# Dispatch buffer of the sparse expert stage: region size, zero padding after each expert's rows, and the row table for spare slots

A Trainium2 kernel in Tile, reviewed for correctness before it was run.

## The reference

~~~python
import numpy as np
import jax
import jax.numpy as jnp
def _softmax(x, axis=-1):
    return jax.nn.softmax(x, axis=axis)
def _gelu(x):
    return jax.nn.gelu(x, approximate=True)
def _silu(x):
    return jax.nn.silu(x)
def _sigmoid(x):
    return jax.nn.sigmoid(x)
def _layernorm(x, axis=-1, eps=1e-05):
    m = jnp.mean(x, axis=axis, keepdims=True)
    v = jnp.var(x, axis=axis, keepdims=True)
    return (x - m) / jnp.sqrt(v + eps)
def _scatter_add(tgt, idx, src, axis=0):
    return tgt.at[idx].add(src)
def _segment_sum(src, seg, n):
    return jax.ops.segment_sum(src, seg, n)
kernel_name = 'mk_adaln_ffn_d2_seqx_r8_8a9123'
def setup_inputs(seed: int=0):
    np.random.seed(seed)
    _w = jnp.asarray
    def _rec_inputs():
        import jax
        import jax.numpy as jnp
        _rk = jax.random.key(seed)
        x = -7.109e-05 + 0.9999 * jax.random.normal(jax.random.fold_in(_rk, 1), (128, 32, 256), jnp.float32)
        _lenS = 32 - jax.random.randint(jax.random.fold_in(_rk, 7), (128,), 0, max(1, 32 // 4) + 1, jnp.int32)
        _lenS2 = 32 - jax.random.randint(jax.random.fold_in(_rk, 8), (128,), 0, max(1, 32 // 4) + 1, jnp.int32)
        itok_B_0_6 = jax.random.randint(jax.random.fold_in(_rk, 11), (128,), 0, 7, jnp.int32)
        itok_B_1_198 = jax.random.randint(jax.random.fold_in(_rk, 12), (128,), 1, 199, jnp.int32)
        return (x, itok_B_0_6, itok_B_1_198)
    x, itok_B_0_6, itok_B_1_198 = _rec_inputs()
    def _L0_cond_setup():
        import jax, jax.numpy as jnp
        import numpy as np
        B, T, D_IN, D_OUT = (16, 256, 256, 256)
        N_ADAPTERS, RANK = (8, 16)
        key = jax.random.key(seed)
        k_x, k_w, k_a, k_b, k_s, k_idx = jax.random.split(key, 6)
        x = jax.random.normal(k_x, (B, T, D_IN), dtype=jnp.float32)
        W = jax.random.normal(k_w, (D_OUT, D_IN), dtype=jnp.float32) * (1.0 / np.sqrt(D_IN))
        A = jax.random.normal(k_a, (N_ADAPTERS, RANK, D_IN), dtype=jnp.float32) * 0.02
        Bm = jax.random.normal(k_b, (N_ADAPTERS, D_OUT, RANK), dtype=jnp.float32) * 0.02
        scalings = jnp.ones((N_ADAPTERS,), dtype=jnp.float32)
        adapter_idx = jax.random.randint(k_idx, (B,), 0, N_ADAPTERS, dtype=jnp.int32)
        return {'x': x, 'W': W, 'A': A, 'Bm': Bm, 'scalings': scalings, 'adapter_idx': adapter_idx}
    _L0_cond_all = _L0_cond_setup()
    _L0_cond_in = {k: v for k, v in _L0_cond_all.items() if k in ('W', 'A', 'Bm', 'scalings')}
    del _L0_cond_all
    def _L0_ffn_setup():
        import jax, jax.numpy as jnp
        import numpy as np
        TOP_K = 2
        NUM_EXPERTS = 8
        ROUTE_SCALE = 1.0
        key = jax.random.key(seed)
        ks = jax.random.split(key, 8)
        bs, slen, dim, hidden, E = (4, 128, 256, 128, NUM_EXPERTS)
        s = 0.02
        return {'x': jax.random.normal(ks[0], (bs, slen, dim), jnp.float32), 'gate_w': jax.random.normal(ks[1], (E, dim), jnp.float32) * s, 'w1': jax.random.normal(ks[2], (E, hidden, dim), jnp.float32) * s, 'w2': jax.random.normal(ks[3], (E, dim, hidden), jnp.float32) * s, 'w3': jax.random.normal(ks[4], (E, hidden, dim), jnp.float32) * s, 'ws1': jax.random.normal(ks[5], (hidden, dim), jnp.float32) * s, 'ws2': jax.random.normal(ks[6], (dim, hidden), jnp.float32) * s, 'ws3': jax.random.normal(ks[7], (hidden, dim), jnp.float32) * s}
    _L0_ffn_all = _L0_ffn_setup()
    _L0_ffn_in = {k: v for k, v in _L0_ffn_all.items() if k in ('gate_w', 'w1', 'w2', 'w3', 'ws1', 'ws2', 'ws3')}
    del _L0_ffn_all
    def _L1_cond_setup():
        import jax, jax.numpy as jnp
        import numpy as np
        B, C, T = (128, 32, 256)
        S, D = (200, 32)
        key = jax.random.key(seed)
        k1, k2, k3 = jax.random.split(key, 3)
        x = jax.random.normal(k1, (B, C, T), dtype=jnp.float32)
        conditions = jax.random.randint(k2, (B,), 0, S, dtype=jnp.int64)
        weights = jax.random.normal(k3, (S, C, D), dtype=jnp.float32) / jnp.sqrt(jnp.float32(C))
        return {'x': x, 'conditions': conditions, 'weights': weights}
    _L1_cond_all = _L1_cond_setup()
    _L1_cond_in = {k: v for k, v in _L1_cond_all.items() if k in ('weights',)}
    del _L1_cond_all
    def _L1_ffn_setup():
        import jax, jax.numpy as jnp
        import numpy as np
        ACT_BITS = 8
        HIDDEN = 256
        INTERMEDIATE = 512
        EPS = 1e-05
        def fwht(x):
            shape = x.shape
            n = shape[-1]
            x = x.reshape(-1, n)
            h = 1
            while h < n:
                x = x.reshape(-1, n // (2 * h), 2, h)
                a, b = (x[:, :, 0, :], x[:, :, 1, :])
                x = jnp.stack((a + b, a - b), axis=2).reshape(-1, n)
                h *= 2
            return (x * (1.0 / np.sqrt(n))).reshape(shape)
        def _ste(x, q):
            return x + jax.lax.stop_gradient(q - x)
        def act_quant(x, bits):
            qb = float(2 ** (bits - 1) - 1)
            scale = qb / jnp.clip(jnp.max(jnp.abs(x), axis=-1, keepdims=True), EPS, None)
            q = jnp.clip(jnp.round(x * scale), -qb, qb) / scale
            return _ste(x, q)
        def weight_quant(w):
            scale = jnp.clip(jnp.mean(jnp.abs(w)), EPS, None)
            q = jnp.clip(jnp.round(w / scale), -1.0, 1.0) * scale
            return _ste(w, q)
        def hbitlinear(x, w, bits):
            xq = act_quant(fwht(x), bits)
            wq = weight_quant(w)
            return jnp.einsum('bsd,fd->bsf', xq, wq)
        key = jax.random.key(seed)
        k1, k2, k3 = jax.random.split(key, 3)
        hidden_states = jax.random.normal(k1, (4, 512, HIDDEN), dtype=jnp.float32)
        w_up = jax.random.normal(k2, (INTERMEDIATE, HIDDEN), dtype=jnp.float32) * 0.02
        w_down = jax.random.normal(k3, (HIDDEN, INTERMEDIATE), dtype=jnp.float32) * 0.02
        return {'hidden_states': hidden_states, 'w_up': w_up, 'w_down': w_down}
    _L1_ffn_all = _L1_ffn_setup()
    _L1_ffn_in = {k: v for k, v in _L1_ffn_all.items() if k in ('w_up', 'w_down')}
    del _L1_ffn_all
    return {'x': x, 'itok_B_0_6': itok_B_0_6, 'itok_B_1_198': itok_B_1_198, 'L0_cond_W': _L0_cond_in['W'], 'L0_cond_A': _L0_cond_in['A'], 'L0_cond_Bm': _L0_cond_in['Bm'], 'L0_cond_scalings': _L0_cond_in['scalings'], 'L0_ffn_gate_w': _L0_ffn_in['gate_w'], 'L0_ffn_w1': _L0_ffn_in['w1'], 'L0_ffn_w2': _L0_ffn_in['w2'], 'L0_ffn_w3': _L0_ffn_in['w3'], 'L0_ffn_ws1': _L0_ffn_in['ws1'], 'L0_ffn_ws2': _L0_ffn_in['ws2'], 'L0_ffn_ws3': _L0_ffn_in['ws3'], 'L1_cond_weights': _L1_cond_in['weights'], 'L1_ffn_w_up': _L1_ffn_in['w_up'], 'L1_ffn_w_down': _L1_ffn_in['w_down']}
def reference(x, itok_B_0_6, itok_B_1_198, L0_cond_W, L0_cond_A, L0_cond_Bm, L0_cond_scalings, L0_ffn_gate_w, L0_ffn_w1, L0_ffn_w2, L0_ffn_w3, L0_ffn_ws1, L0_ffn_ws2, L0_ffn_ws3, L1_cond_weights, L1_ffn_w_up, L1_ffn_w_down):
    import jax
    import jax.numpy as jnp
    def _L0_cond_ref(x, W, A, Bm, scalings, adapter_idx):
        import jax, jax.numpy as jnp
        import numpy as np
        B, T, D_IN, D_OUT = (16, 256, 256, 256)
        N_ADAPTERS, RANK = (8, 16)
        H = jnp.einsum('btd,od->bto', x, W)
        A_b = A[adapter_idx]
        B_b = Bm[adapter_idx]
        s_b = scalings[adapter_idx]
        xa = jnp.einsum('btd,brd->btr', x, A_b)
        delta = jnp.einsum('btr,bor->bto', xa, B_b)
        delta = jax.lax.stop_gradient(delta * s_b[:, None, None])
        return H + delta
    def _L0_ffn_ref(x, gate_w, w1, w2, w3, ws1, ws2, ws3):
        import jax, jax.numpy as jnp
        import numpy as np
        TOP_K = 2
        NUM_EXPERTS = 8
        ROUTE_SCALE = 1.0
        bs, slen, dim = x.shape
        xf = x.reshape(-1, dim)
        logits = (xf @ gate_w.T).astype(jnp.float32)
        scores = jax.nn.sigmoid(logits)
        top_scores, sel_idx = jax.lax.top_k(scores, TOP_K)
        top_scores = top_scores * ROUTE_SCALE
        routed = jnp.zeros_like(xf)
        for k in range(TOP_K):
            xs = xf * top_scores[:, k][:, None]
            h1 = jnp.einsum('td,ehd->teh', xs, w1)
            h3 = jnp.einsum('td,ehd->teh', xs, w3)
            h = jax.nn.silu(h1) * h3
            onehot = jax.nn.one_hot(sel_idx[:, k], NUM_EXPERTS, dtype=h.dtype)
            routed = routed + jnp.einsum('teh,te,edh->td', h, onehot, w2)
        shared = jax.nn.silu(xf @ ws1.T) * (xf @ ws3.T) @ ws2.T
        out = (shared + routed).reshape(bs, slen, dim)
        return out
    def _L1_cond_ref(x, conditions, weights):
        import jax, jax.numpy as jnp
        import numpy as np
        B, C, T = (128, 32, 256)
        S, D = (200, 32)
        w = weights[conditions]
        return jnp.einsum('bct,bcd->bdt', x, w)
    def _L1_ffn_ref(hidden_states, w_up, w_down):
        import jax, jax.numpy as jnp
        import numpy as np
        ACT_BITS = 8
        HIDDEN = 256
        INTERMEDIATE = 512
        EPS = 1e-05
        def fwht(x):
            shape = x.shape
            n = shape[-1]
            x = x.reshape(-1, n)
            h = 1
            while h < n:
                x = x.reshape(-1, n // (2 * h), 2, h)
                a, b = (x[:, :, 0, :], x[:, :, 1, :])
                x = jnp.stack((a + b, a - b), axis=2).reshape(-1, n)
                h *= 2
            return (x * (1.0 / np.sqrt(n))).reshape(shape)
        def _ste(x, q):
            return x + jax.lax.stop_gradient(q - x)
        def act_quant(x, bits):
            qb = float(2 ** (bits - 1) - 1)
            scale = qb / jnp.clip(jnp.max(jnp.abs(x), axis=-1, keepdims=True), EPS, None)
            q = jnp.clip(jnp.round(x * scale), -qb, qb) / scale
            return _ste(x, q)
        def weight_quant(w):
            scale = jnp.clip(jnp.mean(jnp.abs(w)), EPS, None)
            q = jnp.clip(jnp.round(w / scale), -1.0, 1.0) * scale
            return _ste(w, q)
        def hbitlinear(x, w, bits):
            xq = act_quant(fwht(x), bits)
            wq = weight_quant(w)
            return jnp.einsum('bsd,fd->bsf', xq, wq)
        h = hbitlinear(hidden_states, w_up, ACT_BITS)
        h = jnp.square(jax.nn.relu(h))
        return hbitlinear(h, w_down, ACT_BITS)
    x = x + _L0_ffn_ref(_L0_cond_ref(x, L0_cond_W, L0_cond_A, L0_cond_Bm, L0_cond_scalings, itok_B_0_6), L0_ffn_gate_w, L0_ffn_w1, L0_ffn_w2, L0_ffn_w3, L0_ffn_ws1, L0_ffn_ws2, L0_ffn_ws3)
    x = x + _L1_ffn_ref(_L1_cond_ref(x, itok_B_1_198, L1_cond_weights), L1_ffn_w_up, L1_ffn_w_down)
    return x
_drawn_inputs = setup_inputs
def setup_inputs(seed=0):
    import zlib
    import numpy as np
    out = dict(_drawn_inputs(seed))
    spreads = {'L0_cond_scalings': (1.0, 0.2)}
    factors = {}
    for name, (base, spread) in spreads.items():
        noise = np.random.default_rng([zlib.crc32(name.encode()), seed]).standard_normal(out[name].shape)
        drawn = base * np.exp(spread * noise) if base else spread * noise
        out[name] = jnp.asarray(drawn.astype(out[name].dtype))
    for name, factor in factors.items():
        out[name] = (out[name] * factor).astype(out[name].dtype)
    return out
~~~

## The kernel before

This version produced NaN or inf:

~~~text
NonfiniteError: xs_84 has 20328 nan elements, 60.15625%
~~~

~~~python
from contextlib import ExitStack
import concourse.bass as bass
import concourse.tile as tile
from concourse import mybir
from concourse._compat import with_exitstack
F32 = mybir.dt.float32
BF16 = mybir.dt.bfloat16
I32 = mybir.dt.int32
AF = mybir.ActivationFunctionType
ALU = mybir.AluOpType
AX = mybir.AxisListType
P = 128
D = 256
B, T = 128, 32
NT = B * T // P
GT = 4
NG = NT // GT
GB = GT * P // T
E = 8
FF = 512
EPS = 1e-5
QB = 127.0
MAGIC = 12582912.0
NSLOT = 72
REG = B * T
ROW = D + E
WCOL = 3 * D
C_ID, C_H, C_HS, C_TRI, C_E16, C_N16, C_C32 = 0, 128, 256, 640, 704, 712, 713
C_U, C_EREG, C_EW, C_EI, C_I, NCONST = 714, 842, 850, 858, 866, 866 + NSLOT
@with_exitstack
def tile_kernel(
    ctx: ExitStack,
    tc: tile.TileContext,
    x: bass.AP,
    idx0: bass.AP,
    idx1: bass.AP,
    W: bass.AP,
    A: bass.AP,
    Bm: bass.AP,
    scal: bass.AP,
    gate_w: bass.AP,
    w1: bass.AP,
    w2: bass.AP,
    w3: bass.AP,
    ws1: bass.AP,
    ws2: bass.AP,
    ws3: bass.AP,
    cw: bass.AP,
    w_up: bass.AP,
    w_down: bass.AP,
    consts: bass.AP,
    out: bass.AP,
):
    nc = tc.nc
    PSUM = bass.MemoryType.PSUM
    xt = x.rearrange("b t d -> (b t) d").rearrange("(g n p) d -> g p n d", p=P, n=GT)
    ot = out.rearrange("b t d -> (b t) d").rearrange("(g n p) d -> g p n d", p=P, n=2)
    cpool = ctx.enter_context(tc.tile_pool(name="cpool", bufs=1))
    small = ctx.enter_context(tc.tile_pool(name="small", bufs=3))
    turn = [0]
    def evac(dst, src):
        turn[0] += 1
        if turn[0] % 2:
            nc.vector.tensor_copy(dst, src)
        else:
            nc.scalar.copy(dst, src)
    cst = cpool.tile([P, NCONST], F32, name="cst")
    nc.sync.dma_start(cst, consts)
    ident = cst[:, C_ID : C_ID + P]
    had = cst[:, C_H : C_H + P]
    had256 = [cst[:, C_HS : C_HS + D], cst[:, C_HS + P : C_HS + P + D]]
    tri = cst[:, C_TRI : C_TRI + 64].rearrange("p (e j) -> p e j", j=E)
    xg = [cpool.tile([P, GT, D], F32, name=f"x{g}") for g in range(NG)]
    bd = cpool.tile([P, NT, P], F32, name="bd")
    wg = cpool.tile([P, NT, T], F32, name="wg")
    upT = cpool.tile([P, 2, FF], BF16, name="upT")
    dnT = cpool.tile([P, 4, D], BF16, name="dnT")
    ones = cpool.tile([P, P], F32, name="ones")
    magic = cpool.tile([P, 1], F32, name="magic")
    kq = cpool.tile([P, 2], F32, name="kq")
    dest = cpool.tile([P, NG, 2, GT], I32, name="dest")
    slot = cpool.tile([P, NG, 2, GT], I32, name="slot")
    nc.gpsimd.memset(ones, 1.0)
    nc.gpsimd.memset(magic, MAGIC)
    dram = ctx.enter_context(tc.tile_pool(name="dram", bufs=1, space=bass.MemoryType.DRAM))
    xs = dram.tile([E * REG, ROW], F32, name="xs")
    ys = dram.tile([NSLOT * P, D], F32, name="ys")
    with tc.tile_pool(name="moe", bufs=1) as moe:
        hc = [moe.tile([P, GT, ROW], F32, name=f"hc{g}") for g in range(NG)]
        wall = moe.tile([P, E * WCOL], F32, name="wall")
        wv = wall.rearrange("p (e w) -> p e w", w=WCOL)
        ws13 = moe.tile([P, 2, 2, P], F32, name="ws13")
        ws2T = moe.tile([P, D], F32, name="ws2T")
        cum = moe.tile([P, NG + 1, E], BF16, name="cum")
        onb = moe.tile([P, P], BF16, name="onb")
        upper = moe.tile([P, P], BF16, name="upper")
        oh = moe.tile([P, NSLOT, E], F32, name="oh")
        tab = moe.tile([P, 2, NSLOT], I32, name="tab")
        with tc.tile_pool(name="stage", bufs=1) as stage, tc.tile_pool(
            name="work1", bufs=2
        ) as work, tc.tile_pool(name="ps_t", bufs=2, space=PSUM) as ps_t, tc.tile_pool(
            name="ps_a", bufs=1, space=PSUM
        ) as ps_a, tc.tile_pool(name="ps_m", bufs=4, space=PSUM) as ps_m, tc.tile_pool(
            name="ps_l", bufs=1, space=PSUM
        ) as ps_l:
            wn = stage.tile([P, 2, D], F32, name="wn")
            an = stage.tile([P, D], F32, name="an")
            bn = stage.tile([P, 2, E, 16], F32, name="bn")
            gn = stage.tile([E, D], F32, name="gn")
            i0 = stage.tile([P, B], I32, name="i0")
            i1 = stage.tile([P, B], I32, name="i1")
            sb = stage.tile([P, E], F32, name="sb")
            w1n = stage.tile([P, E, D], F32, name="w1n")
            w3n = stage.tile([P, E, D], F32, name="w3n")
            w2n = stage.tile([P, E, 2, P], F32, name="w2n")
            ws1n = stage.tile([P, D], F32, name="ws1n")
            ws3n = stage.tile([P, D], F32, name="ws3n")
            ws2n = stage.tile([P, 2, P], F32, name="ws2n")
            upn = stage.tile([P, 4, D], F32, name="upn")
            dnn = stage.tile([P, 2, FF], F32, name="dnn")
            nc.scalar.dma_start(wn, W.rearrange("(c p) d -> p c d", p=P))
            nc.sync.dma_start(xg[0], xt[0])
            for c in range(2):
                nc.scalar.dma_start(
                    bn[:, c], Bm[:, c * P : (c + 1) * P, :].rearrange("n p r -> p n r")
                )
            nc.scalar.dma_start(gn, gate_w)
            nc.sync.dma_start(an, A.rearrange("n r d -> (n r) d"))
            nc.gpsimd.dma_start(
                i0, idx0.rearrange("(o b) -> o b", o=1).partition_broadcast(P)
            )
            nc.gpsimd.dma_start(
                sb, scal.rearrange("(o e) -> o e", o=1).partition_broadcast(P)
            )
            nc.gpsimd.dma_start(
                i1, idx1.rearrange("(o b) -> o b", o=1).partition_broadcast(P)
            )
            for g in range(1, NG):
                nc.sync.dma_start(xg[g], xt[g])
            nc.scalar.dma_start(w1n, w1.rearrange("e h d -> h e d"))
            nc.scalar.dma_start(w3n, w3.rearrange("e h d -> h e d"))
            nc.scalar.dma_start(ws1n, ws1)
            nc.scalar.dma_start(ws3n, ws3)
            nc.scalar.dma_start(ws2n, ws2.rearrange("(c p) h -> p c h", p=P))
            for e in range(E):
                nc.sync.dma_start(w2n[:, e], w2[e].rearrange("(c p) h -> p c h", p=P))
            nc.sync.dma_start(upn, w_up.rearrange("(j p) d -> p j d", p=P))
            nc.sync.dma_start(dnn, w_down.rearrange("(j p) f -> p j f", p=P))
            nc.gpsimd.memset(onb, 1.0)
            nc.gpsimd.memset(cum[:, 0], 0.0)
            nc.vector.tensor_copy(upper, cst[:, C_U : C_U + P])
            scol = stage.tile([P, 1], F32, name="scol")
            stmp = stage.tile([P, E], F32, name="stmp")
            mask = stage.tile([P, B], F32, name="mask")
            nc.vector.tensor_tensor(stmp, sb, cst[:, C_E16 : C_E16 + E], ALU.mult)
            nc.vector.tensor_reduce(scol, stmp, AX.X, ALU.add)
            nc.vector.tensor_scalar(
                mask, i0, cst[:, C_N16 : C_N16 + 1], scol, ALU.is_equal, ALU.mult
            )
            def bank(pool, tag, name):
                return pool.tile([P, 512], F32, tag=tag, name=name)
            WT = stage.tile([P, 2, ROW], F32, name="WT")
            AT = stage.tile([P, 2, P], F32, name="AT")
            BT = stage.tile([P, ROW], F32, name="BT")
            GW = stage.tile([P, 2, E], F32, name="GW")
            pt = bank(ps_t, "t", "pt_w")
            for k in range(2):
                for c in range(2):
                    nc.tensor.transpose(
                        pt[:, k * D + c * P : k * D + (c + 1) * P],
                        wn[:, c, k * P : (k + 1) * P],
                        ident,
                    )
            evac(WT[:, :, :D], pt.rearrange("p (k o) -> p k o", k=2))
            pt = bank(ps_t, "t", "pt_ab")
            for k in range(2):
                nc.tensor.transpose(
                    pt[:, k * P : (k + 1) * P], an[:, k * P : (k + 1) * P], ident
                )
                nc.tensor.transpose(
                    pt[:, D + k * P : D + (k + 1) * P],
                    bn[:, k].rearrange("p n r -> p (n r)"),
                    ident,
                )
            evac(AT.rearrange("p k o -> p (k o)"), pt[:, :D])
            evac(BT[:, :D], pt[:, D:])
            pt = bank(ps_t, "t", "pt_g")
            for k in range(2):
                nc.tensor.transpose(
                    pt[:, k * E : (k + 1) * E], gn[:, k * P : (k + 1) * P], ident[:E, :E]
                )
            evac(GW.rearrange("p k o -> p (k o)"), pt[:, : 2 * E])
            pt = bank(ps_t, "t", "pt_gw")
            for k in range(3):
                for c in range(2):
                    nc.tensor.matmul(
                        pt[:, k * E : (k + 1) * E],
                        wn[:, c, k * P : (k + 1) * P]
                        if k < 2
                        else bn[:, c].rearrange("p n r -> p (n r)"),
                        GW[:, c],
                        start=(c == 0),
                        stop=(c == 1),
                    )
            evac(WT[:, :, D:], pt[:, : 2 * E].rearrange("p (k e) -> p k e", k=2))
            evac(BT[:, D:], pt[:, 2 * E : 3 * E])
            def transpose_x(g):
                xT = work.tile([P, 2, GT * P], F32, tag="xT", name=f"xT{g}")
                for k in range(2):
                    pt = bank(ps_t, "t", f"pt_x{g}_{k}")
                    for n in range(GT):
                        nc.tensor.transpose(
                            pt[:, n * P : (n + 1) * P],
                            xg[g][:, n, k * P : (k + 1) * P],
                            ident,
                        )
                    nc.scalar.copy(xT[:, k], pt)
                return xT
            def project(g, xT):
                pa = bank(ps_a, "a", f"pa{g}")
                for k in range(2):
                    nc.tensor.matmul(pa, AT[:, k], xT[:, k], start=(k == 0), stop=(k == 1))
                xa = work.tile([P, GT * P], F32, tag="xa", name=f"xa{g}")
                nc.vector.tensor_tensor(
                    xa.rearrange("p (b t) -> p b t", t=T),
                    pa.rearrange("p (b t) -> p b t", t=T),
                    mask[:, g * GB : (g + 1) * GB].unsqueeze(2).to_broadcast([P, GB, T]),
                    ALU.mult,
                )
                for n in range(GT):
                    cols = slice(n * P, (n + 1) * P)
                    ph = ps_m.tile([P, ROW], F32, tag="m", name=f"ph{g}_{n}")
                    for k in range(2):
                        nc.tensor.matmul(
                            ph, xT[:, k, cols], WT[:, k], start=(k == 0), stop=False
                        )
                    nc.tensor.matmul(ph, xa[:, cols], BT, start=False, stop=True)
                    nc.scalar.copy(hc[g][:, n], ph)
            def route(g):
                lg = hc[g][:, :, D:]
                s = small.tile([P, GT, E], F32, tag="s", name=f"s{g}")
                nc.vector.tensor_scalar(s, lg, -88.0, None, ALU.max)
                nc.scalar.activation(s, s, AF.Exp, scale=-1.0)
                nc.vector.tensor_scalar(s, s, 1.0, None, ALU.add)
                nc.vector.reciprocal(s, s)
                sj = s.unsqueeze(2).to_broadcast([P, GT, E, E])
                se = s.unsqueeze(3).to_broadcast([P, GT, E, E])
                gt = small.tile([P, GT, E, E], F32, tag="gt", name=f"gt{g}")
                eq = small.tile([P, GT, E, E], F32, tag="eq", name=f"eq{g}")
                nc.vector.tensor_tensor(gt, sj, se, ALU.is_gt)
                nc.vector.tensor_tensor(eq, sj, se, ALU.is_equal)
                eqf = eq.rearrange("p n e j -> p n (e j)")
                nc.vector.tensor_tensor(
                    eqf,
                    eqf,
                    tri.rearrange("p e j -> p (e j)").unsqueeze(1).to_broadcast([P, GT, E * E]),
                    ALU.mult,
                )
                nc.vector.tensor_tensor(gt, gt, eq, ALU.add)
                rank = small.tile([P, GT, E], F32, tag="rank", name=f"rank{g}")
                nc.vector.tensor_reduce(rank, gt, AX.X, ALU.add)
                chosen = small.tile([P, GT, E], BF16, tag="ch", name=f"chosen{g}")
                nc.vector.tensor_scalar(chosen, rank, 2.0, None, ALU.is_lt)
                nc.vector.scalar_tensor_tensor(lg, rank, 2.0, s, ALU.is_lt, ALU.mult)
                before = small.tile([P, GT, E], BF16, tag="before", name=f"before{g}")
                nc.vector.tensor_copy(before[:, 0], cum[:, g])
                for n in range(1, GT):
                    nc.vector.tensor_tensor(
                        before[:, n], before[:, n - 1], chosen[:, n - 1], ALU.add
                    )
                nc.vector.tensor_tensor(
                    cum[:, g + 1], before[:, GT - 1], chosen[:, GT - 1], ALU.add
                )
                pp = ps_l.tile([P, GT, E], F32, tag="l", name=f"pp{g}")
                nc.tensor.matmul(pp, upper, chosen, start=True, stop=False)
                nc.tensor.matmul(pp, onb, before, start=False, stop=True)
                row = small.tile([P, GT, E], F32, tag="row", name=f"row{g}")
                nc.vector.tensor_tensor(
                    row,
                    pp,
                    cst[:, C_EREG : C_EREG + E].unsqueeze(1).to_broadcast([P, GT, E]),
                    ALU.add,
                )
                pick = small.tile([P, 2, GT, E], F32, tag="pick", name=f"pick{g}")
                for i in range(2):
                    nc.vector.scalar_tensor_tensor(
                        pick[:, i], rank, float(i), row, ALU.is_equal, ALU.mult
                    )
                df = small.tile([P, 2, GT], F32, tag="df", name=f"df{g}")
                nc.vector.tensor_reduce(df, pick, AX.X, ALU.add)
                nc.vector.tensor_copy(dest[:, g], df)
                for n in range(GT):
                    for i in range(2):
                        ins = nc.gpsimd.indirect_dma_start(
                            out=xs,
                            out_offset=bass.IndirectOffsetOnAxis(
                                ap=dest[:, g, i, n : n + 1], axis=0
                            ),
                            in_=hc[g][:, n],
                            in_offset=None,
                        ).ins
                        tc.declare_no_dep(ins, group="xs", reason="every pair has its own row")
                        tc.add_to_no_dep_group("xs", ins)
            def expert_weights(e):
                pt = bank(ps_t, "t", f"pt_13_{e}")
                for k in range(2):
                    for i, src in enumerate((w1n, w3n)):
                        nc.tensor.transpose(
                            pt[:, k * D + i * P : k * D + (i + 1) * P],
                            src[:, e, k * P : (k + 1) * P],
                            ident,
                        )
                evac(wv[:, e, : 2 * D], pt)
                if e % 2:
                    pt = bank(ps_t, "t", f"pt_2_{e}")
                    for i in range(2):
                        for c in range(2):
                            nc.tensor.transpose(
                                pt[:, i * D + c * P : i * D + (c + 1) * P],
                                w2n[:, e - 1 + i, c],
                                ident,
                            )
                    evac(
                        wv[:, e - 1 : e + 1, 2 * D :],
                        pt.rearrange("p (i d) -> p i d", i=2),
                    )
            def shared_weights():
                pt = bank(ps_t, "t", "pt_s13")
                for k in range(2):
                    for i, src in enumerate((ws1n, ws3n)):
                        nc.tensor.transpose(
                            pt[:, k * D + i * P : k * D + (i + 1) * P],
                            src[:, k * P : (k + 1) * P],
                            ident,
                        )
                evac(ws13.rearrange("p k i f -> p (k i f)"), pt)
                pt = bank(ps_t, "t", "pt_s2")
                for c in range(2):
                    nc.tensor.transpose(pt[:, c * P : (c + 1) * P], ws2n[:, c], ident)
                evac(ws2T, pt[:, :D])
            def ternary_weights():
                rs = stage.tile([P, 2], F32, name="rs")
                part = stage.tile([P, 2, 16], F32, name="part")
                flat = [upn.rearrange("p j d -> p (j d)"), dnn.rearrange("p j d -> p (j d)")]
                for i in range(2):
                    nc.vector.tensor_reduce(
                        part[:, i],
                        flat[i].rearrange("p (a b) -> p a b", a=16),
                        AX.X,
                        ALU.add,
                        apply_absolute_value=True,
                    )
                nc.vector.tensor_reduce(rs, part, AX.X, ALU.add)
                pw = ps_l.tile([P, 2], F32, tag="l", name="pw")
                nc.tensor.matmul(pw, ones, rs, start=True, stop=True)
                wscale = stage.tile([P, 2], F32, name="wscale")
                wrec = stage.tile([P, 2], F32, name="wrec")
                nc.vector.tensor_scalar(wscale, pw, 1.0 / (FF * D), EPS, ALU.mult, ALU.max)
                nc.vector.reciprocal(wrec, wscale)
                nc.vector.tensor_scalar(kq, wscale, 1.0 / QB, None, ALU.mult)
                for i in range(2):
                    nc.vector.tensor_scalar(
                        flat[i], flat[i], wrec[:, i : i + 1], 1.0, ALU.mult, ALU.min
                    )
                    nc.vector.tensor_scalar(flat[i], flat[i], -1.0, MAGIC, ALU.max, ALU.add)
                for k in range(2):
                    pt = bank(ps_t, "t", f"pt_up{k}")
                    for j in range(4):
                        nc.tensor.transpose(
                            pt[:, j * P : (j + 1) * P], upn[:, j, k * P : (k + 1) * P], ident
                        )
                    nc.vector.tensor_scalar(upT[:, k], pt, -MAGIC, None, ALU.add)
                for h in range(2):
                    pt = bank(ps_t, "t", f"pt_dn{h}")
                    for i in range(2):
                        f = 2 * h + i
                        for j in range(2):
                            nc.tensor.transpose(
                                pt[:, i * D + j * P : i * D + (j + 1) * P],
                                dnn[:, j, f * P : (f + 1) * P],
                                ident,
                            )
                    nc.vector.tensor_scalar(
                        dnT[:, 2 * h : 2 * h + 2].rearrange("p f d -> p (f d)"),
                        pt,
                        -MAGIC,
                        None,
                        ALU.add,
                    )
            def conditions():
                off = stage.tile([P, NT], I32, name="off")
                i1v = i1.rearrange("p (g q) -> p q g", q=4)
                for q in range(4):
                    s = slice(32 * q, 32 * q + 32)
                    nc.vector.tensor_scalar(
                        off[s, :],
                        i1v[s, q, :],
                        32.0,
                        cst[s, C_C32 : C_C32 + 1],
                        ALU.mult,
                        ALU.add,
                    )
                cw_rows = cw.rearrange("s c d -> (s c) d")
                nc.gpsimd.memset(bd, 0.0)
                for n in range(NT):
                    nc.gpsimd.indirect_dma_start(
                        out=wg[:, n, :],
                        out_offset=None,
                        in_=cw_rows,
                        in_offset=bass.IndirectOffsetOnAxis(ap=off[:, n : n + 1], axis=0),
                    )
                for q in range(4):
                    s = slice(32 * q, 32 * q + 32)
                    nc.gpsimd.tensor_copy(bd[s, :, s], wg[s, :, :])
            def slot_table():
                pc = ps_l.tile([P, E], F32, tag="l", name="pc")
                nc.tensor.matmul(pc, onb, cum[:, NG], start=True, stop=True)
                nt = stage.tile([P, E], F32, name="nt")
                nc.vector.tensor_scalar(nt, pc, 1.0 / P, 127.0 / 256, ALU.mult, ALU.add)
                nc.vector.tensor_scalar(nt, nt, MAGIC, -MAGIC, ALU.add, ALU.add)
                st = stage.tile([P, E, E], F32, name="st")
                first = stage.tile([P, E], F32, name="first")
                last = stage.tile([P, E], F32, name="last")
                nc.vector.tensor_tensor(
                    st, tri, nt.unsqueeze(1).to_broadcast([P, E, E]), ALU.mult
                )
                nc.vector.tensor_reduce(first, st, AX.X, ALU.add)
                nc.vector.tensor_tensor(last, first, nt, ALU.add)
                it = cst[:, C_I : C_I + NSLOT].unsqueeze(2).to_broadcast([P, NSLOT, E])
                ended = stage.tile([P, NSLOT, E], F32, name="ended")
                nc.vector.tensor_tensor(
                    oh, it, first.unsqueeze(1).to_broadcast([P, NSLOT, E]), ALU.is_ge
                )
                nc.vector.tensor_tensor(
                    ended, it, last.unsqueeze(1).to_broadcast([P, NSLOT, E]), ALU.is_ge
                )
                nc.vector.tensor_tensor(oh, oh, ended, ALU.subtract)
                base = stage.tile([P, E], F32, name="base")
                nc.vector.scalar_tensor_tensor(
                    base, first, -float(P), cst[:, C_EREG : C_EREG + E], ALU.mult, ALU.add
                )
                sums = stage.tile([P, 2, NSLOT], F32, name="sums")
                for i, v in enumerate((cst[:, C_EW : C_EW + E], base)):
                    nc.vector.tensor_tensor(
                        ended, oh, v.unsqueeze(1).to_broadcast([P, NSLOT, E]), ALU.mult
                    )
                    nc.vector.tensor_reduce(sums[:, i], ended, AX.X, ALU.add)
                nc.vector.tensor_copy(tab[:, 0], sums[:, 0])
                nc.vector.scalar_tensor_tensor(
                    tab[:, 1], cst[:, C_I : C_I + NSLOT], float(P), sums[:, 1], ALU.mult, ALU.add
                )
                return first
            def slots_of_tokens(first):
                nd = NG * 2 * GT
                d = dest.rearrange("p g i n -> p (g i n)")
                e32 = stage.tile([P, nd], I32, name="e32")
                q32 = stage.tile([P, nd], I32, name="q32")
                eh = stage.tile([P, nd, E], F32, name="eh")
                ef = stage.tile([P, nd], F32, name="ef")
                qf = stage.tile([P, nd], F32, name="qf")
                nc.vector.tensor_single_scalar(e32, d, 12, ALU.logical_shift_right)
                nc.vector.tensor_single_scalar(q32, d, REG - 1, ALU.bitwise_and)
                nc.vector.tensor_copy(ef, e32)
                nc.vector.tensor_copy(qf, q32)
                nc.vector.tensor_tensor(
                    eh,
                    ef.unsqueeze(2).to_broadcast([P, nd, E]),
                    cst[:, C_EI : C_EI + E].unsqueeze(1).to_broadcast([P, nd, E]),
                    ALU.is_equal,
                )
                nc.vector.tensor_tensor(
                    eh, eh, first.unsqueeze(1).to_broadcast([P, nd, E]), ALU.mult
                )
                nc.vector.tensor_reduce(ef, eh, AX.X, ALU.add)
                nc.vector.scalar_tensor_tensor(
                    slot.rearrange("p g i n -> p (g i n)"), ef, float(P), qf, ALU.mult, ALU.add
                )
            xT = transpose_x(0)
            for g in range(NG):
                nxt = transpose_x(g + 1) if g + 1 < NG else None
                project(g, xT)
                if g > 0:
                    route(g - 1)
                if 2 <= g < 6:
                    expert_weights(2 * g - 4)
                    expert_weights(2 * g - 3)
                elif g == 6:
                    shared_weights()
                elif g == 7:
                    ternary_weights()
                xT = nxt
            route(NG - 1)
            first = slot_table()
            slots_of_tokens(first)
            conditions()
        with tc.tile_pool(name="work2", bufs=3) as work, tc.tile_pool(
            name="ps_t", bufs=2, space=PSUM
        ) as ps_t, tc.tile_pool(name="ps_g", bufs=3, space=PSUM) as ps_g, tc.tile_pool(
            name="ps_h", bufs=1, space=PSUM
        ) as ps_h, tc.tile_pool(name="ps_o", bufs=2, space=PSUM) as ps_o:
            def shared_up(g):
                hT = work.tile([P, 2, GT * P], F32, tag="hT", name=f"hT{g}", bufs=2)
                for k in range(2):
                    pt = ps_t.tile([P, 512], F32, tag="t", name=f"pt_h{g}_{k}")
                    for n in range(GT):
                        nc.tensor.transpose(
                            pt[:, n * P : (n + 1) * P],
                            hc[g][:, n, k * P : (k + 1) * P],
                            ident,
                        )
                    evac(hT[:, k], pt)
                pgs = []
                for i in range(2):
                    pg = ps_g.tile([P, 512], F32, tag="g", name=f"pgs{g}_{i}")
                    for k in range(2):
                        nc.tensor.matmul(
                            pg, ws13[:, k, i], hT[:, k], start=(k == 0), stop=(k == 1)
                        )
                    pgs.append(pg)
                sil = work.tile([P, 512], F32, tag="sils", name=f"sils{g}", bufs=2)
                hid = work.tile([P, 512], F32, tag="hids", name=f"hids{g}", bufs=2)
                nc.scalar.activation(sil, pgs[0], AF.Silu)
                nc.vector.tensor_tensor(hid, pgs[1], sil, ALU.mult)
                return hid
            def shared_down(g, hid):
                for h in range(2):
                    po = ps_o.tile([P, 2, D], F32, tag="o", name=f"pos{g}_{h}")
                    for i in range(2):
                        n = 2 * h + i
                        nc.tensor.matmul(
                            po[:, i], hid[:, n * P : (n + 1) * P], ws2T, start=True, stop=True
                        )
                    v = xg[g][:, 2 * h : 2 * h + 2]
                    nc.vector.tensor_tensor(v, po, v, ALU.add)
            regs = {}
            why = "a sum over a one-hot row: one of eight columns, or one of 256 starts of tiles"
            def reg(engine, which, j, most):
                key = (engine, j // 16)
                if key not in regs:
                    lo = 16 * (j // 16)
                    regs[key] = nc.values_load_multi_w_load_instructions(
                        tab[0:1, which, lo : min(lo + 16, NSLOT)],
                        engines=[engine],
                        min_val=0,
                        max_val=most,
                        skip_runtime_bounds_check_because=why,
                    )[1]
                return regs[key][j % 16]
            xts = {}
            def fetch(u):
                xin = work.tile([P, 2, ROW], F32, tag="xin", name=f"xin{u}", bufs=6)
                for i in range(2):
                    r = reg(mybir.EngineType.SP, 1, 2 * u + i, (E * REG) - P)
                    nc.sync.dma_start(xin[:, i], xs[bass.ds(r, P), :])
                xts[u] = xin
            def turn_rows(u):
                xin = xts[u]
                pt = ps_t.tile([P, 2, 2, P], F32, tag="t", name=f"pt_s{u}")
                for i in range(2):
                    for k in range(2):
                        nc.tensor.transpose(
                            pt[:, i, k], xin[:, i, k * P : (k + 1) * P], ident
                        )
                xT = work.tile([P, 2, 2, P], F32, tag="xTs", name=f"xTs{u}")
                evac(xT, pt)
                cm = small.tile([P, 2, E], F32, tag="cm", name=f"cm{u}")
                c = small.tile([P, 2], F32, tag="c", name=f"c{u}", bufs=4)
                nc.vector.tensor_tensor(cm, xin[:, :, D:], oh[:, 2 * u : 2 * u + 2], ALU.mult)
                nc.vector.tensor_reduce(c, cm, AX.X, ALU.add)
                return xT, c
            def gate_up(u, xT, c):
                pg = ps_g.tile([P, 2, 2, P], F32, tag="g", name=f"pg{u}")
                sil = work.tile([P, 2, P], F32, tag="sil", name=f"sil{u}")
                hid = work.tile([P, 2, P], F32, tag="hid", name=f"hid{u}")
                for i in range(2):
                    w = reg(mybir.EngineType.PE, 0, 2 * u + i, (E - 1) * WCOL)
                    for k in range(2):
                        nc.tensor.matmul(
                            pg[:, i].rearrange("p a f -> p (a f)"),
                            xT[:, i, k],
                            wall[:, bass.ds(w + k * D, D)],
                            start=(k == 0),
                            stop=(k == 1),
                        )
                    ci = c[:, i : i + 1]
                    nc.scalar.activation(sil[:, i], pg[:, i, 0], AF.Silu, scale=ci)
                    nc.vector.scalar_tensor_tensor(
                        hid[:, i], pg[:, i, 1], ci, sil[:, i], ALU.mult, ALU.mult
                    )
                return hid
            def turn_hidden(u, hid):
                ph = ps_h.tile([P, 2, P], F32, tag="h", name=f"phd{u}")
                for i in range(2):
                    nc.tensor.transpose(ph[:, i], hid[:, i], ident)
                hT = work.tile([P, 2, P], F32, tag="hidT", name=f"hidT{u}")
                evac(hT, ph)
                return hT
            def down(u, hT):
                po = ps_o.tile([P, 2, D], F32, tag="o", name=f"po{u}")
                for i in range(2):
                    w = reg(mybir.EngineType.PE, 0, 2 * u + i, (E - 1) * WCOL)
                    nc.tensor.matmul(
                        po[:, i], hT[:, i], wall[:, bass.ds(w + 2 * D, D)], start=True, stop=True
                    )
                y = work.tile([P, 2, D], F32, tag="y", name=f"y{u}")
                evac(y, po)
                nc.scalar.dma_start(
                    ys[2 * u * P : (2 * u + 2) * P, :].rearrange("(i p) d -> p i d", p=P), y
                )
            hid = None
            for g in range(NG + 1):
                nxt = shared_up(g) if g < NG else None
                if g > 0:
                    shared_down(g - 1, hid)
                hid = nxt
            NU = NSLOT // 2
            AHEAD = 4
            for u in range(AHEAD):
                fetch(u)
            a, b, c_ = {}, {}, {}
            for s in range(NU + 3):
                if s + AHEAD < NU:
                    fetch(s + AHEAD)
                if s < NU:
                    a[s] = turn_rows(s)
                if 1 <= s < NU + 1:
                    b[s - 1] = gate_up(s - 1, *a.pop(s - 1))
                if 2 <= s < NU + 2:
                    c_[s - 2] = turn_hidden(s - 2, b.pop(s - 2))
                if 3 <= s:
                    down(s - 3, c_.pop(s - 3))
    def gather(g):
        for i in range(2):
            for n in range(GT):
                nc.gpsimd.indirect_dma_start(
                    out=xg[g][:, n],
                    out_offset=None,
                    in_=ys,
                    in_offset=bass.IndirectOffsetOnAxis(ap=slot[:, g, i, n : n + 1], axis=0),
                    compute_op=ALU.add,
                )
    for g in range(NG):
        gather(g)
    G3 = NT // 2
    work = ctx.enter_context(tc.tile_pool(name="work3", bufs=2))
    ps_a = ctx.enter_context(tc.tile_pool(name="ps_a", bufs=2, space=PSUM))
    ps_q = ctx.enter_context(tc.tile_pool(name="ps_q", bufs=2, space=PSUM))
    ps_u = ctx.enter_context(tc.tile_pool(name="ps_u", bufs=2, space=PSUM))
    ps_r = ctx.enter_context(tc.tile_pool(name="ps_r", bufs=2, space=PSUM))
    TG = 2 * P
    def x_of(n):
        return xg[n // GT][:, n % GT]
    def clip_round(v):
        nc.vector.tensor_scalar(v, v, MAGIC + QB, MAGIC - QB, ALU.min, ALU.max)
    def condition(g):
        pa = ps_a.tile([P, 2, TG], F32, tag="a", name=f"py{g}")
        for i in range(2):
            n = 2 * g + i
            for k in range(2):
                nc.tensor.matmul(
                    pa[:, k, i * P : (i + 1) * P],
                    x_of(n)[:, k * P : (k + 1) * P],
                    bd[:, n],
                    start=True,
                    stop=True,
                )
        yT = work.tile([P, 2, TG], F32, tag="yT", name=f"yT{g}")
        nc.scalar.copy(yT, pa)
        return yT
    def quantize1(g, yT):
        pf = ps_a.tile([P, 2, D], F32, tag="a", name=f"pf{g}")
        for i in range(2):
            for k in range(2):
                nc.tensor.matmul(
                    pf[:, i],
                    yT[:, k, i * P : (i + 1) * P],
                    had256[k],
                    start=(k == 0),
                    stop=(k == 1),
                )
        m = small.tile([P, 2], F32, tag="m", name=f"m{g}")
        sc = small.tile([P, 2], F32, tag="sc", name=f"sc{g}")
        s1 = small.tile([P, 2], F32, tag="s1", name=f"s1_{g}")
        s2 = small.tile([P, 2], F32, tag="s2", name=f"s2_{g}", bufs=6)
        nc.vector.tensor_reduce(m, pf, AX.X, ALU.max, apply_absolute_value=True)
        nc.vector.tensor_scalar(m, m, EPS, None, ALU.max)
        nc.vector.reciprocal(sc, m)
        nc.vector.tensor_scalar(sc, sc, QB, None, ALU.mult)
        nc.vector.tensor_scalar(s1, m, kq[:, 0:1], None, ALU.mult)
        nc.vector.scalar_tensor_tensor(s2, s1, FF**-0.5, s1, ALU.mult, ALU.mult)
        q1 = work.tile([P, 2, D], F32, tag="q1", name=f"q1_{g}")
        for i in range(2):
            nc.scalar.activation(
                q1[:, i], pf[:, i], AF.Identity, bias=magic, scale=sc[:, i : i + 1]
            )
        clip_round(q1)
        return q1, s2
    def up(g, q1):
        pq = ps_q.tile([P, 2, TG], F32, tag="q", name=f"pq{g}")
        for k in range(2):
            for i in range(2):
                nc.tensor.transpose(
                    pq[:, k, i * P : (i + 1) * P], q1[:, i, k * P : (k + 1) * P], ident
                )
        qT = work.tile([P, 2, TG], BF16, tag="qT", name=f"qT{g}")
        nc.vector.tensor_scalar(qT, pq, -MAGIC, None, ALU.add)
        r = work.tile([P, 4, TG], F32, tag="r", name=f"r{g}")
        for h in range(2):
            pu = ps_u.tile([P, 2, TG], F32, tag="u", name=f"pu{g}_{h}")
            for i in range(2):
                f = 2 * h + i
                for k in range(2):
                    nc.tensor.matmul(
                        pu[:, i],
                        upT[:, k, f * P : (f + 1) * P],
                        qT[:, k],
                        start=(k == 0),
                        stop=(k == 1),
                    )
            nc.scalar.activation(r[:, 2 * h : 2 * h + 2], pu, AF.Relu)
        nc.scalar.activation(r, r, AF.Square)
        a = work.tile([P, 4, TG], F32, tag="a4", name=f"a{g}")
        b = work.tile([P, 4, TG], F32, tag="b4", name=f"b{g}")
        rv = r.rearrange("p (s v) t -> p s v t", v=2)
        av = a.rearrange("p (s v) t -> p s v t", v=2)
        nc.gpsimd.tensor_tensor(av[:, :, 0], rv[:, :, 0], rv[:, :, 1], ALU.add)
        nc.gpsimd.tensor_tensor(av[:, :, 1], rv[:, :, 0], rv[:, :, 1], ALU.subtract)
        nc.vector.tensor_tensor(b[:, 0:2], a[:, 0:2], a[:, 2:4], ALU.add)
        nc.vector.tensor_tensor(b[:, 2:4], a[:, 0:2], a[:, 2:4], ALU.subtract)
        return b
    def quantize2(g, b, s2):
        q2 = work.tile([P, 2, FF], F32, tag="q2", name=f"q2_{g}")
        dq = small.tile([P, 2], F32, tag="dq", name=f"dq{g}")
        for i in range(2):
            pr = ps_r.tile([P, FF], F32, tag="r", name=f"pr{g}_{i}")
            for f in range(4):
                nc.tensor.matmul(
                    pr[:, f * P : (f + 1) * P],
                    b[:, f, i * P : (i + 1) * P],
                    had,
                    start=True,
                    stop=True,
                )
            m = small.tile([P, 1], F32, tag="m2", name=f"m2_{g}_{i}")
            sc = small.tile([P, 1], F32, tag="sc2", name=f"sc2_{g}_{i}")
            s2i = s2[:, i : i + 1]
            nc.vector.tensor_reduce(m, pr, AX.X, ALU.max, apply_absolute_value=True)
            nc.vector.tensor_scalar(m, m, s2i, EPS, ALU.mult, ALU.max)
            nc.vector.reciprocal(sc, m)
            nc.vector.tensor_scalar(sc, sc, s2i, QB, ALU.mult, ALU.mult)
            nc.vector.tensor_scalar(dq[:, i : i + 1], m, kq[:, 1:2], None, ALU.mult)
            nc.scalar.activation(q2[:, i], pr, AF.Identity, bias=magic, scale=sc)
        clip_round(q2)
        return q2, dq
    def down2(g, q2, dq):
        pd = ps_a.tile([P, 2, D], F32, tag="a", name=f"pd{g}")
        o = work.tile([P, 2, D], F32, tag="o", name=f"o{g}")
        for i in range(2):
            pq = ps_q.tile([P, 4, P], F32, tag="q", name=f"pq2_{g}_{i}")
            for f in range(4):
                nc.tensor.transpose(pq[:, f], q2[:, i, f * P : (f + 1) * P], ident)
            qT = work.tile([P, 4, P], BF16, tag="qT2", name=f"qT2_{g}_{i}")
            nc.scalar.activation(qT, pq, AF.Copy, bias=-MAGIC)
            for f in range(4):
                nc.tensor.matmul(pd[:, i], qT[:, f], dnT[:, f], start=(f == 0), stop=(f == 3))
        for i in range(2):
            nc.vector.scalar_tensor_tensor(
                o[:, i], pd[:, i], dq[:, i : i + 1], x_of(2 * g + i), ALU.mult, ALU.add
            )
        nc.sync.dma_start(ot[g], o)
    y, q1, b4, q2 = {}, {}, {}, {}
    s2s = {}
    for s in range(G3 + 4):
        if s >= 4:
            down2(s - 4, *q2.pop(s - 4))
        if 3 <= s < G3 + 3:
            q2[s - 3] = quantize2(s - 3, b4.pop(s - 3), s2s.pop(s - 3))
        if 2 <= s < G3 + 2:
            b4[s - 2] = up(s - 2, q1.pop(s - 2))
        if 1 <= s < G3 + 1:
            q1[s - 1], s2s[s - 1] = quantize1(s - 1, y.pop(s - 1))
        if s < G3:
            y[s] = condition(s)
_INS = [
    "x",
    "itok_B_0_6",
    "itok_B_1_198",
    "L0_cond_W",
    "L0_cond_A",
    "L0_cond_Bm",
    "L0_cond_scalings",
    "L0_ffn_gate_w",
    "L0_ffn_w1",
    "L0_ffn_w2",
    "L0_ffn_w3",
    "L0_ffn_ws1",
    "L0_ffn_ws2",
    "L0_ffn_ws3",
    "L1_cond_weights",
    "L1_ffn_w_up",
    "L1_ffn_w_down",
]
def _constants():
    import numpy as np
    h = np.ones((1, 1), np.float32)
    while h.shape[0] < P:
        h = np.block([[h, h], [h, -h]])
    c = np.zeros((P, NCONST), np.float32)
    p = np.arange(P)
    e = np.arange(E)
    c[:, C_ID : C_ID + P] = np.eye(P)
    c[:, C_H : C_H + P] = h
    c[:, C_HS : C_HS + 3 * P] = np.concatenate([h, h, -h], axis=1) / 16.0
    c[:, C_TRI : C_TRI + E * E] = (e[None, :] < e[:, None]).reshape(1, -1)
    c[:, C_E16 : C_E16 + E] = p[:, None] // 16 == e[None, :]
    c[:, C_N16] = p // 16
    c[:, C_C32] = p % 32
    c[:, C_U : C_U + P] = p[:, None] < p[None, :]
    c[:, C_EREG : C_EREG + E] = e[None, :] * REG
    c[:, C_EW : C_EW + E] = e[None, :] * WCOL
    c[:, C_EI : C_EI + E] = e[None, :]
    c[:, C_I : C_I + NSLOT] = np.arange(NSLOT)[None, :]
    return c
def kernel(**inputs):
    import numpy as np
    import concourse.bacc as bacc
    from concourse.bass_utils import run_bass_kernel_spmd
    nc = bacc.Bacc("TRN2", target_bir_lowering=False, num_devices=1)
    arrays, args = {}, []
    for name in _INS + ["consts"]:
        a = np.ascontiguousarray(_constants() if name == "consts" else inputs[name])
        arrays[f"in_{name}"] = a
        args.append(
            nc.dram_tensor(f"in_{name}", a.shape, mybir.dt.from_np(a.dtype), kind="ExternalInput").ap()
        )
    args.append(nc.dram_tensor("out_0", (B, T, D), F32, kind="ExternalOutput").ap())
    with tile.TileContext(nc) as tc:
        tile_kernel(tc, *args)
    r = run_bass_kernel_spmd(nc, [arrays], core_ids=[0])
    return r.results[0]["out_0"]
~~~

## The change

Every 128-row tile read back from the expert-sorted DRAM buffer `xs` should hold only written, finite rows. Each expert's region is doubled to 8192 rows. After the counts are known, a 128-row block of zeros is stored at `count + region start` for every expert, so the partly filled last tile is completed with zeros. Slots past the last used tile read row 0 with a zero gate, and the shift and mask that decode `dest` follow the new region size.

~~~diff
--- before.py
+++ after.py
@@ -21,9 +21,10 @@
 EPS = 1e-5
 QB = 127.0
 MAGIC = 12582912.0
 NSLOT = 72
-REG = B * T
+REG = 2 * B * T
+REG_BITS = 13
 ROW = D + E
 WCOL = 3 * D
 C_ID, C_H, C_HS, C_TRI, C_E16, C_N16, C_C32 = 0, 128, 256, 640, 704, 712, 713
 C_U, C_EREG, C_EW, C_EI, C_I, NCONST = 714, 842, 850, 858, 866, 866 + NSLOT
@@ -146,8 +147,11 @@
                 nc.sync.dma_start(w2n[:, e], w2[e].rearrange("(c p) h -> p c h", p=P))
             nc.sync.dma_start(upn, w_up.rearrange("(j p) d -> p j d", p=P))
             nc.sync.dma_start(dnn, w_down.rearrange("(j p) f -> p j f", p=P))
             nc.gpsimd.memset(onb, 1.0)
+            zeros = stage.tile([P, ROW], F32, name="zeros")
+            cnt = stage.tile([P, E], F32, name="cnt")
+            nc.gpsimd.memset(zeros, 0.0)
             nc.gpsimd.memset(cum[:, 0], 0.0)
             nc.vector.tensor_copy(upper, cst[:, C_U : C_U + P])
             scol = stage.tile([P, 1], F32, name="scol")
             stmp = stage.tile([P, E], F32, name="stmp")
@@ -414,10 +418,11 @@
                     nc.gpsimd.tensor_copy(bd[s, :, s], wg[s, :, :])
             def slot_table():
                 pc = ps_l.tile([P, E], F32, tag="l", name="pc")
                 nc.tensor.matmul(pc, onb, cum[:, NG], start=True, stop=True)
+                nc.vector.tensor_copy(cnt, pc)
                 nt = stage.tile([P, E], F32, name="nt")
-                nc.vector.tensor_scalar(nt, pc, 1.0 / P, 127.0 / 256, ALU.mult, ALU.add)
+                nc.vector.tensor_scalar(nt, cnt, 1.0 / P, 127.0 / 256, ALU.mult, ALU.add)
                 nc.vector.tensor_scalar(nt, nt, MAGIC, -MAGIC, ALU.add, ALU.add)
                 st = stage.tile([P, E, E], F32, name="st")
                 first = stage.tile([P, E], F32, name="first")
                 last = stage.tile([P, E], F32, name="last")
@@ -445,21 +450,40 @@
                         ended, oh, v.unsqueeze(1).to_broadcast([P, NSLOT, E]), ALU.mult
                     )
                     nc.vector.tensor_reduce(sums[:, i], ended, AX.X, ALU.add)
                 nc.vector.tensor_copy(tab[:, 0], sums[:, 0])
+                ti = cst[:, C_I : C_I + NSLOT]
+                inside = stage.tile([P, NSLOT], F32, name="inside")
                 nc.vector.scalar_tensor_tensor(
-                    tab[:, 1], cst[:, C_I : C_I + NSLOT], float(P), sums[:, 1], ALU.mult, ALU.add
+                    inside, ti, last[:, E - 1 : E], ti, ALU.is_lt, ALU.mult
+                )
+                nc.vector.scalar_tensor_tensor(
+                    tab[:, 1], inside, float(P), sums[:, 1], ALU.mult, ALU.add
                 )
                 return first
+            def pad():
+                ends = small.tile([P, E], I32, tag="ends", name="ends")
+                nc.vector.tensor_tensor(ends, cnt, cst[:, C_EREG : C_EREG + E], ALU.add)
+                rows = nc.values_load_multi_w_load_instructions(
+                    ends[0:1, :],
+                    engines=[mybir.EngineType.SP],
+                    min_val=0,
+                    max_val=E * REG - P,
+                    skip_runtime_bounds_check_because="a count of at most 4096 past a region's start",
+                )[1]
+                for e in range(E):
+                    ins = nc.sync.dma_start(xs[bass.ds(rows[e], P), :], zeros).ins
+                    tc.declare_no_dep(ins, group="xs", reason="no pair has a row of the padding")
+                    tc.add_to_no_dep_group("xs", ins)
             def slots_of_tokens(first):
                 nd = NG * 2 * GT
                 d = dest.rearrange("p g i n -> p (g i n)")
                 e32 = stage.tile([P, nd], I32, name="e32")
                 q32 = stage.tile([P, nd], I32, name="q32")
                 eh = stage.tile([P, nd, E], F32, name="eh")
                 ef = stage.tile([P, nd], F32, name="ef")
                 qf = stage.tile([P, nd], F32, name="qf")
-                nc.vector.tensor_single_scalar(e32, d, 12, ALU.logical_shift_right)
+                nc.vector.tensor_single_scalar(e32, d, REG_BITS, ALU.logical_shift_right)
                 nc.vector.tensor_single_scalar(q32, d, REG - 1, ALU.bitwise_and)
                 nc.vector.tensor_copy(ef, e32)
                 nc.vector.tensor_copy(qf, q32)
                 nc.vector.tensor_tensor(
@@ -490,8 +514,9 @@
                     ternary_weights()
                 xT = nxt
             route(NG - 1)
             first = slot_table()
+            pad()
             slots_of_tokens(first)
             conditions()
         with tc.tile_pool(name="work2", bufs=3) as work, tc.tile_pool(
             name="ps_t", bufs=2, space=PSUM
~~~

## The check

The check is the build for the chip, then a run in the instruction-level simulator with its race detector on. The run must end, and the outputs must be finite and agree with the reference within bounds. The ways it can end:

A. it passes
B. a data race: two accesses to the same memory (SBUF, PSUM or DRAM) that nothing orders, a PSUM bank conflict among them
C. a semaphore race: a wait that different increments can meet, or an increment or clear that is not ordered with a wait and can change what the wait sees
D. deadlock or hang: instructions wait on each other for ever, whether the build finds the cycle, the simulator stops, or the run times out
E. NaN or inf turns up in an output or on the way
F. wrong values: finite, but they differ from the reference by more than the check allows
G. a read of memory that was never written or still holds another tile's data, or an access out of bounds
H. the build refuses the kernel: no space, an operand or instruction that the hardware rules do not allow, or a check of the builder such as low-precision accumulation
I. the chip stops the program with an error

## The review, before the run

**Coverage of `xs`.** This is what broke before: 20328 / 264 = 77 unwritten rows in one tile.
- Expert e's scatters fill rows `e*8192 .. e*8192+cnt-1`. `pad()` stores 128 rows from `ends = cnt + EREG`.
- The last tile ends at 128·ceil(cnt/128) ≤ cnt + 127, so it is covered. With cnt = 51 mod 128, the missing 77 rows are the first 77 of the pad.
- Spare slots have `inside` = 0 and an all-zero `oh` row, so `tab[:, 1]` = 0. Rows 0..127 are always written, even if expert 0 has no tokens.
- Their gate `c` is 0 and the weight column is 0, so `y` is a finite 0.

**Overlap of unordered writers.** `declare_no_dep` removes the order between the pads (SP queue) and the scatters (Pool queue), and the two can be in flight together.
- A token picks an expert at most once, so cnt ≤ 4096. A pad ends by row 4096 + 127 of its region, below 8192, so pads never meet another region.
- A pad starts exactly where its expert's scattered rows end. By real address, no two writers share a byte.
- A detector that took the whole tensor for a dynamic address would complain. The 256 scatters already relied on real addresses.

**Readers of `xs`.** `nc.sync.dma_start(xin[:, i], xs[bass.ds(r, P), :])` is outside the group, so it must wait for all 256 scatters and all 8 pads. Sharing the SP queue with the pads would not be enough: the Trainium skill's page "DMA: Bandwidth & Descriptors" says only the completion semaphore orders a read after a write. This relies on the dependency tracker keeping every member of the group and not only the newest writer. The pads are now the newest, on a different queue, so this place deserves the least trust.

**Index arithmetic.**
- `REG_BITS` = 13 and `REG - 1` = 8191 match 8192. `C_EREG` is rebuilt from `REG`.
- The largest row is below 65536, exact in fp32. `cum` and `before` hold at most 32 per partition, exact in bf16.
- `nt`: r = 0 gives k + 0.496, which rounds to k. r = 1 gives k + 0.504, which rounds to k + 1. r = 127 gives k + 1.488, which rounds to k + 1.
- At most 71 tiles are used, within 72 slots.
- `max_val=E*REG - P` keeps `bass.ds(rows[e], P)` inside `xs`. The largest real start is 57344 + 4096.

**Buffers.**
- `zeros` is memset on Pool and read by the pads. Its slot is freed only after they finish, and `work2` reuses the space after that.
- `pc` is copied to `cnt` before the single bank of `ps_l` is needed again.
- `ends` has its own tag, and its chain PE → Vector → SP has no cycle.

**Space.** Phase one takes about 62.2 KB (`cpool`), 9.7 (`small`), 65.0 (`moe`), 54.9 (`stage`) and 12.3 (`work1`). That is 204 KB against about 212,800 bytes, so the added 1.5 KB fits. PSUM stays at 8 banks in each phase.

**Registers.** Eight more SP registers are loaded before the chunks of 16 in `reg`. They die once the pads are issued. The chunk loads built before, so the risk is small.

**Code past the old failure point.**
- `gate_up` applies `c` inside Silu and again on the w3 half, which equals scaling the input.
- `wall` offsets reach 5376 + 512 + 256 = 6144, its exact width.
- All 72 slots write `ys` before `gather`. The two accumulating gathers per tile write the same `xg` slice, so they are ordered.
- Both Hadamard steps match the natural order: `[h,h]`/`[h,-h]` for 256, and the a/b butterflies times `had` for 512.
- Quantised integers up to 127 are exact in bf16. The s1² · 512^-0.5 scale matches.
- A near-tie in the top two would move one token by a few thousandths at most.

A: 73%, B: 9%, C: 1%, D: 3%, E: 4%, F: 3%, G: 2%, H: 4%, I: 1%
Forecast: A

## The result

The version passed the check. It also gave the right result on a Trainium2 chip.

## Why

**What the earlier run shows.** The version before stopped with `xs_84 has 20328 nan elements, 60.15625%`. That is 20328 of 33792 elements, and 33792 is 128 rows of 264. The NaN part is exactly 77 whole rows, so one 128-row read reached 77 rows past the 51 that had been written. The simulator fills unwritten memory with NaN, which fits. The changed version passes and is right on the chip.

**Rows behind each count.** Expert e's scattered rows end at `e*REG + cnt`. `pad()` stores 128 rows of `zeros` from `ends`, which is `cnt` plus `C_EREG`. The last tile of a region ends at most 127 rows past the count, so the block always covers it. `zeros` is `[P, ROW]`, so the eight gate columns are filled as well. A block only `D` wide would have left `xin[:, :, D:]` unwritten in those rows.

**Spare slots.** At most 71 of the 72 slots can hold rows, since eight experts add at most 127 padding rows each to 8192 pairs. For a spare slot the one-hot row `oh` is zero, so the old table gave row `j*128`. At least 64 slots are in use, so spare slots lie among 64 to 71. With `REG` = 8192 they would read rows between 8192 and 9215, in the first 1024 rows of expert 1's region, whatever its count. `inside` multiplies the slot number by `is_lt` against `last[:, E - 1 : E]`, so the table gives row 0. Rows 0 to 127 are always written by expert 0's tokens and its pad. The gate sum is then zero and the output is a finite zero that no token gathers.

**Unordered writers.** `tc.declare_no_dep(ins, group="xs", ...)` lets pads on the SP queue and scatters on the Pool queue overlap in time. That is safe only because their bytes differ. A pad starts at the row after its expert's last pair. Its last row is at most row 4223 of an 8192-row region, because a token can choose an expert only once. With the old `REG` of 4096, a count above 3968 would have put the pad into the next region, or past the end of `xs` for expert 7. Whether these inputs have such a count is not shown.

**Reads after both kinds of write.** `nc.sync.dma_start(xin[:, i], xs[bass.ds(r, P), :])` is not in the group, so Tile must order it behind every member. Sharing the SP queue with the pads would not do this. The finite values, the clean race detector and the chip result all agree with proper waits, though the waits themselves are not printed.

**Decoding `dest`.** `REG_BITS` = 13 and `REG - 1` split the row into expert and position. Had the shift stayed at 12, a row of expert 1 would have decoded as 2 and taken expert 2's `first`. The result would have been wrong, and finite as long as the slots stayed inside `ys` (not run).

**Not settled.** The 77 rows fit the last tile of some expert, and the message does not say which. With the old `REG` of 4096, spare slots read rows between 8192 and 9215, in expert 2's region, so a spare slot with 51 written rows would have read the same rows as expert 2's own last tile. No run has only `pad()` or only `inside`, so their separate shares are reasoning from the code. A larger `REG` may also be a guarantee that these inputs never needed.

## On a chip

The chip run also gave the right result, so for these inputs little stays open. The simulator's NaN fill is what exposed the unwritten rows, and nothing shown says what unwritten DRAM holds on a chip, so a missing pad might go unseen there. That sharing a queue does not make a later DMA's read wait for an earlier DMA's write, and that the full completion count shows the data has landed, rests on the Trainium skill's page "DMA: Bandwidth & Descriptors".

## The review in hindsight

The forecast was right. The deciding step was turning the message into rows: "20328 / 264 = 77 unwritten rows in one tile". The review then showed for both kinds of read, a region's last tile and a spare slot, that every row now has a writer. The other needed step was closing the overlap of unordered writers with real bounds, "cnt ≤ 4096" and a pad ending "by row 4096 + 127".

One count is wrong. "The 256 scatters" appears, and later "all 256 scatters and all 8 pads". `route` issues `GT` × 2 = 8 scatters per group, and there are 8 groups, so there are 64. Each moves 128 rows, which gives the 8192 pairs that the review's bound of 71 tiles rests on. The slip does not touch the argument, because a reader must wait for all members whatever their number.

The review took the failing tile to be a partly filled last one, "With cnt = 51 mod 128". That holds even if a spare slot made the failing read, because under the old region size such a slot would have read the same rows as expert 2's own last tile.

## What to carry to other kernels

When a buffer is filled by counts known only at run time and read back in fixed tiles, list every row each read can touch, including the tail of the last tile and the slots that hold nothing, and name a writer for each. Dividing the element count of a NaN message by the row length can suggest whether whole rows are missing. When the dependency between writers is declared away, bound each one's first and last row, and carry a new region size into every shift, mask and limit that decodes it.
